# A change to a kernel

A Trainium2 kernel in raw Bass. Each change is traced through the code before it is run; then its result is given, and at the end why.

## The inputs

From the reference program:

~~~python
kernel_name = 'mk_vit_tower_d2_tok_img1024_r4_d8ce14'
~~~

The reference program's inputs, by name, type and shape:

~~~text
x: float32 [16, 3, 96, 96]
L0_tok_W_lin: float32 [256, 768]
L0_tok_b_lin: float32 [256]
L0_tok_class_token: float32 [1, 1, 256]
L0_tok_position_embeddings: float32 [1, 37, 256]
L0_attn_w_q: float32 [256, 1024]
L0_attn_w_k: float32 [256, 1024]
L0_attn_w_v: float32 [256, 1024]
L0_attn_w_o: float32 [1024, 256]
L0_attn_rel_bias_table: float32 [32, 16]
L0_ffn_router_w: float32 [7, 256]
L0_ffn_w_gate: float32 [7, 256, 1024]
L0_ffn_w_up: float32 [7, 256, 1024]
L0_ffn_w_down: float32 [7, 1024, 256]
L0_ffn_sw_gate: float32 [1, 256, 1024]
L0_ffn_sw_up: float32 [1, 256, 1024]
L0_ffn_sw_down: float32 [1, 1024, 256]
L1_attn_W_delta: float32 [256, 256]
L1_attn_b_delta: float32 [256]
L1_attn_W_value: float32 [256, 256]
L1_attn_b_value: float32 [256]
L1_ffn_W_r: float32 [256, 256]
L1_ffn_W_k: float32 [256, 256]
L1_ffn_W_v: float32 [256, 256]
L1_ffn_mu_r: float32 [256]
L1_ffn_mu_k: float32 [256]
~~~

## The kernel

This version passes the check below. Parts that the changes do not touch are left out, as marked.

~~~python
import math
from contextlib import ExitStack
import numpy as np
import concourse.bass as bass
from concourse import mybir
F32 = mybir.dt.float32
F32R = mybir.dt.float32r
ACT = mybir.ActivationFunctionType
ALU = mybir.AluOpType
AX = mybir.AxisListType
P = 128
B = 16
# ... lines 13 to 16 left out
N = B * T
D = 256
KD = D // P
FP = 3 * PATCH * PATCH
KF = FP // P
HEADS = 16
DH = 64
INNER = HEADS * DH
HP = INNER // P
HID = 1024
KH = HID // P
E = 7
NX = E + 1
C = 2
NC = N // C
BC = B // C
NPC = BC * NP
PAIRS = B // 2
# ... lines 35 to 40 stand in the diff
SLOTS = 256
ST = SLOTS // P
W1 = KD * HID
BUCKETS = 32
EPS = 1e-5
MC = [(0, 0), (1, 0), (0, 1), (1, 1)]
# ... lines 47 to 57 stand in the diff
YLAST = E * SLOTS
# ... lines 59 to 65 stand in the diff
            return ctx.enter_context(nc.sbuf_tensor(name, [P, cols], dt))
        def sem(name):
            return ctx.enter_context(nc.semaphore(name))
        ws = sb("w_stage", 3 * W1)
        vreg = sb("v_region", PAIRS * INNER)
        hT = sb("hT", KD * N)
        xnf = sb("xn_f32", KD * NT)
        xc = sb("x_centred", KD * N)
        sq = sb("x_squared", KD * N)
        rstd = sb("rstd", N)
        eps = sb("eps", 1)
# ... lines 77 to 80 left out
        bias = sb("bias_pair", HEADS * T2)
        stat = sb("softmax_stats", 3 * 3 * 8)
        pb = sb("params", PB)
        cb = sb("consts", CB)
        tb = sb("bias_table", HEADS)
        ones = sb("ones_over_d", P)
        zero = sb("zeros", P)
        small = sb("small", 24)
        wh = sb("w_hi", 3 * W1, F32R)
        wl = sb("w_lo", 3 * W1, F32R)
        cr = sb("c_region", 2 * HP * N, F32R)
        xh = sb("xn_hi", KD * NT, F32R)
        xl = sb("xn_lo", KD * NT, F32R)
        ps = ctx.enter_context(nc.psum_tensor("ps", [P, 8, 512], F32))
# ... lines 95 to 108 left out
        G = KD * SLOTS
        r0 = 2 * KH * SLOTS
        def xg(e):
            o = 2 * KH * SLOTS + (e % 2) * 2 * G
            return cr[:, o:o + G], cr[:, o + G:o + 2 * G]
# ... lines 114 to 121 stand in the diff
        rx = TT * D
        xt_f, x_rows = vreg[:, 0:rx], vreg[:, rx:rx + E * G]
        l1_s = vreg[:, rx:rx + L1W]
        cbc = vreg[:, 0:E * N]
# ... lines 126 to 135 stand in the diff
        def last_part(i):
            if i < 4:
                return wh[:, L1AT[i]:L1AT[i] + KD * D], wl[:, L1AT[i]:L1AT[i] + KD * D]
            x_h, x_l = xg(NX)
            return x_h[:, 0:KD * D], x_l[:, 0:KD * D]
        tmp = [vreg[:, o:o + KD * N] for o in [L1W + k * KD * N for k in range(4)] + [0, KD * N]]
# ... lines 142 to 148 stand in the diff
        XT = [(0, 4, 7, 0), (4, 8, 7, 0), (8, 10, 6, 0)]
        assert XT[-1][1] == TT * KD
        LG0, POS0, CNT0 = 0, 48, 96
        count_i = ctx.enter_context(nc.sbuf_tensor("count_i", [P, 1], mybir.dt.int32))
        row_i = ctx.enter_context(nc.sbuf_tensor("row_i", [P, 3 * TT], mybir.dt.uint32))
        s = {n: sem(n) for n in (
            "d_par d_const d_table d_l1 d_out "
            "const_set pad_set mask_set bias_mm bias_ev d_bias tok_hi tok_lo tok_mm cls_set h_ready "
# ... lines 157 to 163 stand in the diff
            "up_lo dn0_hi dn0_lo gu_mm silu_ok gate_mul "
            "weighted cbe_set hid_hi hid_lo dn_mm moe_mm l1_hi l1_lo ra_mm ra_sig "
            "mix_mul mix_ok mix_hi mix_lo mixr_lo rk_mm r_sig k_relu k_sq k_hi k_lo vv_mm gated out_ok out0_ok").split()}
        d_patch = [sem(f"d_patch{i}") for i in range(3)]
        d_w = [sem(f"d_w{i}") for i in range(3)]
        w_hi = [sem(f"w_hi{i}") for i in range(3)]
        w_lo = [sem(f"w_lo{i}") for i in range(3)]
        HALVES = ("g0", "u0", "g1", "u1")
        PARTS = HALVES + ("dn",)
        d_e = {n: sem(f"d_{n}") for n in PARTS}
        hi_e = {n: sem(f"hi_{n}") for n in PARTS}
        lo_e = {n: sem(f"lo_{n}") for n in PARTS}
# ... lines 176 to 178 left out
        def bank(k, cols=512, off=0):
            return ps[:, k, off:off + cols]
        def chunk(a, c, width=N):
            return pat(a, c * NC, [width, KD], [1, NC])
        def piece(a, n, rows=KH):
# ... lines 184 to 190 left out
        def v_bank(pair, n):
            return 2 * (pair % 2) + n if pair < PPC else 2 + n
# ... lines 193 to 201 stand in the diff
            for i in range(3):
                for o, x, n in ((wlin_s, w_lin, KF * D // 3), (patch_s, patches, PW // 3)):
                    sp.dma_start(o[:, i * n:(i + 1) * n], x[:, i * n:(i + 1) * n]).then_inc(d_patch[i], 16)
            sp.dma_start(pb[:], par).then_inc(s["d_par"], 16)
            sp.dma_start(cb[:], const).then_inc(s["d_const"], 16)
            sp.dma_start(tb[0:BUCKETS, :], table).then_inc(s["d_table"], 16)
            def part(p):
                return ws[:, p * W1:(p + 1) * W1]
# ... lines 210 to 217 stand in the diff
            sp.wait_ge(s["mask_set"], 1)
            for b2 in range(2):
                sp.dma_start(pat(bias[b2 * T:(b2 + 1) * T, :], b2 * T, [T2, HEADS], [1, T]),
                             bias_q[0:T, :].rearrange("p (h k) -> p h k", h=HEADS)).then_inc(s["d_bias"], 16)
            sp.dma_start(xrows[0:E * SLOTS, :].rearrange("(p r) n -> p (r n)", p=P).rearrange("p (a b) -> p a b", b=P),
                         pat(zero[:], 0, [0, E * SLOTS * D // P // P], [1, P])).then_inc(s["d_zero"], 16)
            sp.dma_start(yrows[YLAST - SLOTS:YLAST, :].rearrange("(p r) n -> p (r n)", p=P).rearrange("p (a b) -> p a b", b=P),
                         pat(zero[:], 0, [0, SLOTS * D // P // P], [1, P])).then_inc(s["d_zero"], 16)
            sp.dma_start(yrows[ZROW:ZROW + P, :].rearrange("p (a b) -> p a b", b=P),
                         pat(zero[:], 0, [0, D // P], [1, P])).then_inc(s["d_zero"], 16)
            def load(n, e, rows=KH):
                x = e % NX
                if n == "dn":
                    sp.dma_start(piece(ws, n, rows).rearrange("p (k n) -> p k n", k=rows),
                                 w_down[x].rearrange("(k p) n -> p k n", p=P)[:, 0:rows, :]).then_inc(d_e[n], 16)
                else:
                    w, j = (w_gate if n[0] == "g" else w_up), int(n[1])
                    sp.dma_start(piece(ws, n),
                                 w[x].rearrange("(k p) n -> p k n", p=P)[:, :, j * (HID // 2):(j + 1) * (HID // 2)]
                                 ).then_inc(d_e[n], 16)
            def reload(n, e, rows=KH):
# ... lines 239 to 244 stand in the diff
            load("u0", 0)
            load("g1", 0)
            load("u1", 0)
            sp.wait_ge(w_lo[2], 2)
# ... lines 249 to 252 left out
            sp.wait_ge(s["d_rows"], 16 * 2 * TT)
            sp.dma_start(x_rows[:, 0:G].rearrange("p (s n) -> p s n", s=ST),
                         xrows[0:SLOTS, :].rearrange("(s p) n -> p s n", p=P)).then_inc(s["d_x1"], 16)
            sp.dma_start(x_rows[:, G:E * G].rearrange("p (s n) -> p s n", n=D),
                         xrows[SLOTS:E * SLOTS, :].rearrange("(s p) n -> p s n", p=P)).then_inc(s["d_x2"], 16)
# ... lines 258 to 269 left out
            for c in range(C):
                if c == 0:
                    sp.wait_ge(s["out0_ok"], 1)
                else:
                    sp.wait_ge(s["out_ok"], KD)
                sp.dma_start(out.rearrange("(m p) n -> p m n", p=P)[:, :, c * NC:(c + 1) * NC],
                             chunk(tmp[5], c)).then_inc(s["d_out"], 16)
            sp.wait_ge(s["d_out"], 16 * C)
        @block.gpsimd
        def _(pool):
            g = nc.gpsimd
            g.memset(ones[:], 1.0 / D).then_inc(s["const_set"], 1)
            g.memset(zero[:], 0.0).then_inc(s["const_set"], 1)
            g.memset(eps[:], EPS).then_inc(s["const_set"], 1)
            for a in (xnf, xh, xl):
                g.memset(pat(a[:], N, [NT, KD], [1, NT - N]).bitcast(F32), 0.0).then_inc(s["pad_set"], 1)
            g.memset(bias[0:T2, :], MASK).then_inc(s["mask_set"], 1)
            def half_low(n, e):
                pool.wait_ge(hi_e[n], e + 1)
                g.tensor_tensor(piece(wl, n), piece(ws, n), piece(wh, n).bitcast(F32),
                                ALU.subtract).then_inc(lo_e[n], 1)
            def down_low(e, rows=KH):
# ... lines 292 to 300 stand in the diff
                    sc = pat(sreg[0:T2, :], (t % 3) * SC, [T2, 8], [1, T2])
                    g.tensor_tensor(sc, sc, pat(stat[0:T2, :], (t % 3) * 24, [1, 8], [0, T2]),
                                    ALU.subtract).then_inc(s["shifted"], 1)
                if t >= 1:
# ... lines 305 to 307 left out
                    g.tensor_tensor(sc, sc, pat(stat[0:T2, :], (u % 3) * 24 + 16, [1, 8], [0, T2]),
                                    ALU.mult).then_inc(s["normed"], 1)
                if 4 <= t < 8:
                    r = slice(2 * W1 + (t - 4) * W1 // 4, 2 * W1 + (t - 3) * W1 // 4)
                    pool.wait_ge(w_hi[2], 2)
                    w = g.tensor_tensor(wl[:, r], ws[:, r], wh[:, r].bitcast(F32), ALU.subtract)
# ... lines 314 to 324 stand in the diff
                    g.indirect_dma_start(xrows, bass.IndirectOffsetOnAxis(ap=row_i[0:n, k * TT + t:k * TT + t + 1], axis=0),
                                         xt_f[0:n, t * D:(t + 1) * D], None).then_inc(s["d_rows"], 16)
            half_low("u0", 1)
            half_low("u1", 1)
            down_low(1)
            pool.wait_ge(s["count_set"], 1)
# ... lines 331 to 389 left out
            for c in range(C):
                pool.wait_ge(s["mix_hi"], 2 * c + 2)
                g.tensor_tensor(chunk(xl[:], c), chunk(tmp[2], c), chunk(xh[:], c).bitcast(F32),
                                ALU.subtract).then_inc(s["mixr_lo"], 1)
            pool.wait_ge(s["gated"], 1)
            g.tensor_tensor(chunk(tmp[5], 0), chunk(hT[:], 0), chunk(tmp[2], 0), ALU.add).then_inc(s["out0_ok"], 1)
        @block.scalar
        def _(act):
# ... lines 398 to 401 left out
            def w_high(p, n):
                a.activation(wh[:, p * W1:p * W1 + n], ws[:, p * W1:p * W1 + n], ACT.Copy).then_inc(w_hi[p], 1)
            for i in range(3):
                act.wait_ge(d_patch[i], 32)
                for o, x, n in ((wh, wlin_s, KF * D // 3), (patch_h, patch_s, PW // 3)):
# ... lines 407 to 412 stand in the diff
                act.wait_ge(s["ln_xc"], 2 * L + c + 1)
                a.activation(chunk(sq[:], c), chunk(xc[:], c), ACT.Square).then_inc(s["ln_sq"], 1)
# ... lines 415 to 421 stand in the diff
                act.wait_ge(s["ln_xn"], 2 * L + c + 1)
                a.activation(chunk(xh[:], c, NT), chunk(xnf[:], c, NT), ACT.Copy).then_inc(s["ln_hi"], 1)
# ... lines 424 to 432 left out
            act.wait_ge(s["const_set"], 3)
            act.wait_ge(s["pad_set"], 3)
            norm(0)
            def v_evac(pair):
                act.wait_ge(s["v_mm"], 2 * pair + 1)
# ... lines 438 to 447 stand in the diff
                if hp >= 2:
                    act.wait_ge(s["sc_mm"], 2 * hp - 2)
# ... lines 450 to 461 left out
            for t in range(2 * HP + 2):
# ... lines 463 to 472 left out
                if t == 3:
                    act.wait_ge(d_w[2], 32)
# ... lines 475 to 482 left out
                if t >= 2:
                    act.wait_ge(s["ctx_mm"], v + 1)
# ... lines 485 to 491 stand in the diff
            def shared_down_high(i, done):
# ... lines 493 to 504 stand in the diff
            shared_down_high(0, s["dn0_hi"])
            def silu(e, u):
                done = 0 if isinstance(e, int) and e == 0 else e * 16 - BACK
                act.wait_ge(s["gu_mm"], done + (u + 1))
                if not (isinstance(e, int) and e == 0 and u < 2):
                    act.wait_ge(s["gate_mul"], done + (u - 1))
                a.activation(silu_b[:, (u % 2) * NC:(u % 2 + 1) * NC], bank(2 * (u % 2), NC),
                             ACT.Silu).then_inc(s["silu_ok"], 1)
            def shared_high(u):
                act.wait_ge(s["gate_mul"], u + 1)
# ... lines 515 to 518 left out
            def tokens_copy(i):
                n0, n1, b, o = XT[i]
                act.wait_ge(s["xt_mm"], i + 1)
                a.activation(xt_f[:, n0 * P:n1 * P], bank(b, (n1 - n0) * P, o), ACT.Copy).then_inc(s["xt_ok"], 1)
            for u in range(FRONT):
# ... lines 524 to 527 left out
                if u == 1:
                    log_exp_tables()
                    root(1, 1)
                    shared_high(1)
# ... lines 532 to 542 stand in the diff
                act.wait_ge(s["rt_shift"], 1)
                a.activation(ex, ex, ACT.Exp).then_inc(s["rt_exp"], 1)
# ... lines 545 to 661 left out
            for i, (m, c) in enumerate(MC):
                act.wait_ge(s["ra_mm"], 2 * i + 1)
                a.activation(tmp[0][:, m * N + c * NC:m * N + (c + 1) * NC], bank(4 + i, NC), ACT.Sigmoid,
                             bias=pb[:, PB_BD + m:PB_BD + m + 1]).then_inc(s["ra_sig"], 1)
# ... lines 666 to 701 left out
        def _(dve):
            v = nc.vector
            chain = [0]
            def link(ins):
                chain[0] += 1
                ins.then_inc(s["dve_chain"], 1)
                dve.wait_ge(s["dve_chain"], chain[0])
            def sub(o, x, hi):
                return v.tensor_tensor(o, x, hi.bitcast(F32), ALU.subtract)
            def w_low(p, n):
                return sub(wl[:, p * W1:p * W1 + n], ws[:, p * W1:p * W1 + n],
                           wh[:, p * W1:p * W1 + n]).then_inc(w_lo[p], 1)
# ... lines 714 to 718 left out
            dve.wait_ge(w_hi[2], 1)
            w_low(2, W1)
            dve.wait_ge(s["d_par"], 16)
            link(v.tensor_tensor(small[:, 0:KD], pb[:, PB_CLS:PB_CLS + KD],
# ... lines 723 to 728 stand in the diff
                                       in0=bank(4 + i, NPC).rearrange("p (b n) -> p b n", b=BC),
                                       scalar=pb[:, PB_BLIN + m:PB_BLIN + m + 1],
                                       in1=pat(pb[:], PB_POS + m * T + 1, [0, BC], [1, NP]),
# ... lines 732 to 738 stand in the diff
                v.tensor_tensor(chunk(xnf[:], c, NT), chunk(xc[:], c), pat(rstd[:], c * NC, [0, KD], [1, NC]),
                                ALU.mult).then_inc(s["ln_xn"], 1)
            def low(L, c):
                dve.wait_ge(s["ln_hi"], 2 * L + c + 1)
                sub(chunk(xl[:], c, NT), chunk(xnf[:], c, NT), chunk(xh[:], c, NT)).then_inc(s["ln_lo"], 1)
# ... lines 744 to 749 stand in the diff
                    if L == 0 and c == 0:
                        dve.wait_ge(s["bias_mm"], 1)
# ... lines 752 to 756 left out
            def v_evac(pair):
                dve.wait_ge(s["v_mm"], 2 * pair + 2)
# ... lines 759 to 768 stand in the diff
                    hp = t // 2
# ... lines 770 to 773 left out
                    v.tensor_tensor(pat(sc, 0, [PPC * T2, 2], [T2, PPC], [1, T2]),
                                    pat(ps[0:T2, 0, :], 0, [512, 2], [T2, PPC], [1, T2]),
                                    pat(bias[0:T2, :], 2 * hp * T2, [T2, 2], [0, PPC], [1, T2]),
                                    ALU.add).then_inc(s["sc_ev"], 1)
                    dve.wait_ge(s["sc_ev"], t + 1)
                    v.tensor_reduce(stat[0:T2, (t % 3) * 24:(t % 3) * 24 + 8], sc.rearrange("p (g k) -> p g k", g=8),
                                    AX.X, ALU.max).then_inc(s["maxed"], 1)
                if 1 <= t <= 2 * HP:
# ... lines 782 to 784 left out
                    v.tensor_reduce(sm, pat(sreg[0:T2, :], (u % 3) * SC, [T2, 8], [1, T2]),
                                    AX.X, ALU.add).then_inc(s["summed"], 1)
# ... lines 787 to 797 left out
            def piece_low(n, e):
                dve.wait_ge(hi_e[n], e + 1)
                sub(piece(wl, n), piece(ws, n), piece(wh, n)).then_inc(lo_e[n], 1)
            def add_attention(i):
                m, c = MC[i]
                r = slice(m * N + c * NC, m * N + (c + 1) * NC)
                dve.wait_ge(s["wo_mm"], i + 1)
                v.tensor_tensor(hT[:, r], hT[:, r], bank(6 - 2 * c + m, NC), ALU.add).then_inc(s["h_ready"], 1)
            def shared_down_low(i, ready, done):
                h = slice(2 * W1 + i * W1 // 2, 2 * W1 + (i + 1) * W1 // 2)
                dve.wait_ge(ready, 1)
                sub(wl[:, h], ws[:, h], wh[:, h]).then_inc(done, 1)
            add_attention(0)
            add_attention(1)
            piece_low("g0", 0)
            centre(1, 0)
            add_attention(2)
# ... lines 815 to 826 stand in the diff
            def shared_low(u):
                dve.wait_ge(s["hid_hi"], u + 1)
                if u >= 4:
# ... lines 830 to 850 stand in the diff
                                pat(mx5, 0, [1, TT], [0, E]), ALU.subtract).then_inc(s["rt_shift"], 1)
            def token_weights():
                dve.wait_ge(s["rt_exp"], 1)
                link(v.tensor_tensor(ex, ex, selm, ALU.mult))
                link(v.tensor_reduce(sm5, pat(ex, 0, [E, TT], [1, E]), AX.X, ALU.add))
                link(v.reciprocal(sm5, sm5))
# ... lines 857 to 879 stand in the diff
                for k in range(2):
                    w = v.scalar_tensor_tensor(out=pat(pick, k * 35, [E, TT], [1, E]), in0=pat(rank, 0, [E, TT], [1, E]),
                                               scalar=float(k), in1=pat(comb, 0, [8, TT], [1, E]),
                                               op0=ALU.is_equal, op1=ALU.mult)
                link(w)
                v.tensor_reduce(tok_w, pat(pick, 0, [E, 2 * TT], [1, E]), AX.X, ALU.add)
            def add_shared(i, done):
# ... lines 887 to 893 stand in the diff
                if u >= 2:
                    dve.wait_ge(s["hid_hi"], u - 1)
                    dve.wait_ge(s["hid_lo"], u - 1)
                v.tensor_tensor(prod_b[:, r], silu_b[:, r], bank(2 * (u % 2) + 1, NC),
                                ALU.mult).then_inc(s["gate_mul"], 1)
# ... lines 899 to 901 left out
                if u == 1:
                    shared_low(0)
                    normal(1, 1)
# ... lines 905 to 919 stand in the diff
                if u == 10:
                    dve.wait_ge(s["dn_mm"], KH)
                    add_shared(0, s["acc_ok"])
                    add_shared(1, s["acc_ok"])
            def rows_low(e):
# ... lines 925 to 927 left out
                sub(pat(x_l, 0, [SLOTS, KD], [1, SLOTS]), pat(src, 0, [SLOTS, KD], [1, SLOTS]) if e == 1 else src,
                    pat(x_h, 0, [SLOTS, KD], [1, SLOTS])).then_inc(s["g_xl"], 1)
            rows_low(1)
            piece_low("g1", 1)
            def back_mul(i):
# ... lines 933 to 937 left out
                v.tensor_tensor(prod_k[:, r], silu_k[:, r], bank(2 * (i % 2) + 1, NC), ALU.mult).then_inc(s["b_mul"], 1)
# ... lines 939 to 1117 left out
            for c in range(C):
                dve.wait_ge(s["k_relu"], c + 1)
                v.tensor_tensor(chunk(tmp[4], c), chunk(tmp[1], c), chunk(tmp[1], c), ALU.mult).then_inc(s["k_sq"], 1)
                dve.wait_ge(s["k_sq"], c + 1)
                dve.wait_ge(s["k_hi"], c + 1)
                sub(chunk(xk_l, c), chunk(tmp[4], c), chunk(xk_h, c)).then_inc(s["k_lo"], 1)
            dve.wait_ge(s["r_sig"], KD)
            dve.wait_ge(s["vv_mm"], KD)
            v.tensor_tensor(chunk(tmp[2], 0), chunk(tmp[0], 0), pat(bank(4), 0, [512, KD], [1, NC]),
                            ALU.mult).then_inc(s["gated"], 1)
            for m in range(KD):
# ... lines 1129 to 1133 left out
                v.tensor_tensor(tmp[5][:, r], hT[:, r], tmp[2][:, r], ALU.add).then_inc(s["out_ok"], 1)
        @block.tensor
        def _(pe):
            mm = nc.tensor.matmul
            def three(o, a_h, a_l, b_h, b_l, start, stop):
# ... lines 1139 to 1144 stand in the diff
                    w_ = slice(k * D + m * P, k * D + (m + 1) * P)
                    x_ = slice(k * NP * B + c * NPC, k * NP * B + (c + 1) * NPC)
                    w = three(bank(4 + i, NPC), wh[:, w_], wl[:, w_], patch_h[:, x_], patch_l[:, x_],
                              k == 0, k == KF - 1)
                    if k == KF - 1:
                        w.then_inc(s["tok_mm"], 1)
# ... lines 1151 to 1174 stand in the diff
            pe.wait_ge(s["d_table"], 16)
            for k in range(T):
                lhs = cb[0:BUCKETS, CB_OH + T - 1 - k:CB_OH + 2 * T - 1 - k]
# ... lines 1178 to 1181 left out
            def value(pair, n):
# ... lines 1183 to 1185 left out
                if pair not in (0, 1):
                    pe.wait_ge(s["v_ev_act"] if n == 0 else s["v_ev_dve"], pair - held + 1)
# ... lines 1188 to 1192 left out
            pe.wait_ge(s["ln_lo"], 1)
# ... lines 1194 to 1196 left out
            pe.wait_ge(s["ln_lo"], 2)
            def project(hp, c, j):
# ... lines 1199 to 1201 left out
                for k in range(KD):
                    w_ = slice(j * W1 + k * INNER + hp * P, j * W1 + k * INNER + (hp + 1) * P)
                    x_ = slice(k * NT + c * NC, k * NT + (c + 1) * NC)
                    w = three(bank(qk_bank(n) + j, NC), wh[:, w_], wl[:, w_], xh[:, x_], xl[:, x_], k == 0, k == KD - 1)
# ... lines 1206 to 1212 stand in the diff
            def output(m, c, k0, k1):
                for k in range(k0, k1):
# ... lines 1215 to 1222 left out
            for t in range(2 * HP + 2):
                if t < 2 * HP:
# ... lines 1225 to 1229 left out
                    for g in range(8):
                        pair, hd = PPC * half + g // 2, g % 2
# ... lines 1232 to 1263 left out
                if t >= 2:
# ... lines 1265 to 1268 left out
                    for g in range(8):
                        pair, hd = PPC * half + g % 4, g // 4
# ... lines 1271 to 1285 left out
            def gate_up(e, u):
                shared = isinstance(e, int) and e == 0
                c, j = unit(u) if shared else (u // KH, u % KH)
                if not (shared and u < 2):
                    pe.wait_ge(s["gate_mul"], u - 1 if shared else e * 16 + (u - 1 - BACK))
# ... lines 1291 to 1297 left out
            def down(e, u, first=False):
# ... lines 1299 to 1302 left out
                for m in range(KD):
                    w_ = slice(2 * W1 + j * D + m * P, 2 * W1 + j * D + (m + 1) * P)
# ... lines 1305 to 1313 stand in the diff
                w.then_inc(s["rt_mm"], 1)
            def turn_tokens(i):
                n0, n1, b, o = XT[i]
                if i == 1:
                    pe.wait_ge(s["xt_ok"], 1)
                if i == 2:
                    pe.wait_ge(s["count_set"], 1)
                for n in range(n0, n1):
                    t, k = n // KD, n % KD
# ... lines 1323 to 1335 stand in the diff
                    pe.wait_ge(s["d_x1"], 16)
                    pe.wait_ge(s["gate_mul"], FRONT - 1)
                else:
                    pe.wait_ge(s["d_x2"], 16)
                for k in range(KD):
                    for st in range(ST):
                        o = bank(0, P, k * SLOTS + st * P) if e == 1 else bank(4 + k, P, SLOTS + st * P)
                        w = nc.tensor.transpose(o, x_rows[:, (e - 1) * G + st * D + k * P:(e - 1) * G + st * D + (k + 1) * P],
                                                ident)
                w.then_inc(s["xg_mm"], 1)
# ... lines 1346 to 1355 stand in the diff
                if u == KH // 2:
                    half_ready(1, 0)
                if u == KH:
                    pe.wait_ge(s["ln_lo"], 4)
# ... lines 1360 to 1362 left out
                if u == 6:
                    pe.wait_ge(lo_e["dn"], 1)
# ... lines 1365 to 1379 stand in the diff
                for i in range(BACK + 2):
                    if i < BACK:
# ... lines 1382 to 1390 left out
                    if i >= 2:
                        j = i - 2
                        if j == 0:
                            pe.wait_ge(lo_e["dn"], NX + 1)
# ... lines 1395 to 1538 left out
def bucket_onehot():
    rp = 36 - np.arange(100)
    half, exact = BUCKETS // 2, BUCKETS // 4
    a = np.abs(rp)
    far = exact + (np.log(np.maximum(a, 1).astype(np.float32) / np.float32(exact))
                   / np.float32(math.log(128 / exact)) * np.float32(half - exact)).astype(np.int32)
    bucket = (rp > 0) * half + np.where(a < exact, a, np.minimum(far, half - 1))
    oh = np.zeros((P, 100), np.float32)
    for j in range(73):
        oh[bucket[j], j] = 1.0
    return oh
def routing_constants():
    p, f = np.arange(P), np.float32
    return np.concatenate([
        (p[:, None] < p[None, :]).astype(f),
        np.ones((P, P), f),
        (p[:, None] + P * np.arange(TT)[None, :] < N).astype(f),
        np.tile(SLOTS * np.arange(E), (P, TT)).astype(f)], axis=1)
def kernel(**inputs):
# ... lines 1558 to 1568 left out
    tri = np.tile((np.arange(E)[None, :] < np.arange(E)[:, None]).astype(np.float32).reshape(1, -1), (P, 1))
    last = [tiles(x[n].T) for n in ("L1_attn_W_delta", "L1_attn_W_value", "L1_ffn_W_r", "L1_ffn_W_k", "L1_ffn_W_v")]
    arrays = {
# ... lines 1572 to 1585 stand in the diff
    for name, a in arrays.items():
        a = np.ascontiguousarray(a)
# ... lines 1588 to 1593 left out
~~~

## The check

Each version is built for the chip and then run in the instruction-level simulator with its race detector on. The run must end, and the outputs must be finite and agree with the reference within bounds. A version can fail by a data race, a semaphore race, a deadlock, NaN or inf, wrong values, a read of memory that it has not written, or a refusal by the build. The simulator fills memory that was never written with NaN and refuses most reads of bytes that still belong to an earlier tile. The race detector takes semaphore waits and drains, with what follows from them, as order. Queue order serves between TensorE's matmuls and transposes, except in the row-tile case below; on another engine it does not order a compute instruction's write after an earlier compute instruction's read, whatever the distance. It also counts as data races, when nothing orders them, two engines on one PSUM bank and 32-partition quadrant, reads included; two matmuls from different row tiles of one tiling mode into one bank and quadrant; and two Pool instructions in which different Q7 cores both read or both write the same 16 partitions, the cores being counted from each operand's start partition. A wait on an engine's compute instruction covers its earlier compute instructions. Most reads of SBUF or PSUM bytes last written under another tensor's name are refused, padding included.

## Change 1, to the kernel above

~~~diff
--- before.py
+++ after.py
@@ -35,6 +35,7 @@
 PPC = PAIRS // C
 NT = 640
 TT = NT // P
+TA = NC // P
 T2 = 2 * T
 SC = 2 * PPC * T2
 MASK = -1e30
@@ -47,11 +48,12 @@
 PB_POS, PB_CLS, PB_BLIN, PB_BD, PB_BV, PB_MUR, PB_MUK, PB_WR = 0, 74, 76, 78, 80, 82, 84, 86
 PB = PB_WR + KD * E
 CB_ID, CB_TRI, CB_OH = 0, P, P + E * E
-CB = CB_OH + 100
+CB_R = CB_OH + 100
 RB_TRI, RB_ONES = 0, P
 RB_REAL = RB_ONES + P
 RB_BASE = RB_REAL + TT
 RB = RB_BASE + TT * E
+CB = CB_R + RB
 FRONT = 12
 BACK = KH * C - FRONT
 XROWS = E * SLOTS + N
@@ -59,7 +61,7 @@
 ZROW = YLAST + SLOTS
 def pat(a, off, *dims):
     return bass.AP(a.tensor, a.offset + off, [list(a.ap[0])] + [list(d) for d in dims])
-def vit_tower(nc, patches, w_lin, par, const, table, w_q, w_k, w_v, w_o, w_gate, w_up, w_down, w_l1, rconst, out):
+def vit_tower(nc, patches, w_lin, par, const, table, w_q, w_k, w_v, w_o, w_gate, w_up, w_down, w_l1, out):
     ctx = ExitStack()
     with ctx:
         def sb(name, cols, dt=F32):
@@ -114,8 +116,7 @@
         r0 += 4 * G
         bh_h, bh_l = cr[:, r0:r0 + BACK * NC], cr[:, r0 + BACK * NC:r0 + 2 * BACK * NC]
         r0 += 2 * BACK * NC
-        tri_r, one_r, sel_r = cr[:, r0:r0 + P], cr[:, r0 + P:r0 + 2 * P], cr[:, r0 + 2 * P:r0 + 2 * P + 8 * TT]
-        assert r0 + 2 * P + 8 * TT <= 2 * HP * N
+        assert r0 <= 2 * HP * N
         silu_g, prod_g = sreg[:, 0:2 * G], sreg[:, 2 * G:4 * G]
         L1W = 5 * KD * D
         XW = B * (T + 1)
@@ -126,10 +127,9 @@
         y_s = vreg[:, rx + E * G:rx + (E + 2) * G]
         back0, back1 = xt_f, vreg[:, rx + (E + 2) * G:rx + (E + 2) * G + TT * D]
         back2 = vreg[:, rx + (E - 2) * G:rx + (E - 2) * G + TT * D]
-        rc0 = L1W + 4 * KD * N
-        assert rx + (E + 2) * G + TT * D <= rc0 and E * N <= rx + E * G
-        rcb = vreg[:, rc0:rc0 + RB]
-        r1 = rc0 + RB
+        r1 = L1W + 4 * KD * N
+        assert rx + (E + 2) * G + TT * D <= r1 and E * N <= rx + E * G
+        rcb = cb[:, CB_R:CB]
         comb, count = vreg[:, r1:r1 + 40], vreg[:, r1 + 40:r1 + 41]
         row_f, tok_w = vreg[:, r1 + 41:r1 + 56], vreg[:, r1 + 56:r1 + 66]
         L1AT = (HID // 2, HID + HID // 2, W1 + HID // 2, W1 + HID + HID // 2)
@@ -142,7 +142,7 @@
         silu_k, prod_k = ptb[:, 2 * NC:4 * NC], sreg[:, 4 * G:4 * G + 2 * NC]
         silu_b, prod_b, wprod_b = (sreg[:, k * 2 * NC:(k + 1) * 2 * NC] for k in range(3))
         route = sreg[:, 4 * G + 2 * NC:3072]
-        ex = route[:, 0:35]
+        ex, sel = route[:, 0:35], route[:, 265:305]
         bias_q = ptb[:, 0:HEADS * T]
         cbe = ptb[:, 0:N]
         ident = cb[:, CB_ID:CB_ID + P]
@@ -157,7 +157,7 @@
             "ln_mean ln_xc ln_sq ln_var ln_log ln_rs ln_xn ln_hi ln_lo "
             "v_mm v_ev_act v_ev_dve q_mm k_mm q_ev k_ev sc_mm sc_ev maxed shifted expd summed recip normed "
             "pt_mm pt_ev ctx_mm ctx_hi ctx_lo wo_mm "
-            "d_rc d_zero d_rows d_x1 d_x2 xt_mm xt_ok sel_set pos_mm count_set rows_set acc_ok acc1_ok "
+            "d_zero d_rows d_x1 d_x2 xt_mm xt_ok sel_set pos_mm count_set rows_set acc_ok acc1_ok "
             "g_mm g_silu g_mul g_hi g_lo xg_mm g_xh g_xl g_y y_ok r_scaled mixed z_ok t_mm "
             "b_mm b_silu b_mul b_hi b_lo b_dn "
             "rt_mm rt_shift rt_exp dve_chain comb_set cb_mm cb_ev "
@@ -193,9 +193,11 @@
         def qk_bank(n):
             return 4 if n == 1 else 6
         def var_bank(L, c):
-            return 6 + c if L == 1 else 4 + 2 * c
+            if L == 1:
+                return bank(6, NC, P * c)
+            return bank(4 + 2 * c, NC)
         def mean_bank(L, c):
-            return 7 if L == 1 and c == 1 else 2 * c
+            return bank(6, NC, P) if L == 1 and c == 1 else bank(2 * c, NC)
         block = ctx.enter_context(nc.Block())
         @block.sync
         def _(sp):
@@ -210,8 +212,8 @@
             def rows(w, k):
                 return w.rearrange("(k p) n -> p k n", p=P)
             sp.dma_start(part(2).rearrange("p (k n) -> p k n", k=KD), rows(w_v, KD)).then_inc(d_w[2], 16)
+            sp.dma_start(part(1).rearrange("p (k n) -> p k n", k=KD), rows(w_k, KD)).then_inc(d_w[1], 16)
             sp.dma_start(part(0).rearrange("p (k n) -> p k n", k=KD), rows(w_q, KD)).then_inc(d_w[0], 16)
-            sp.dma_start(part(1).rearrange("p (k n) -> p k n", k=KD), rows(w_k, KD)).then_inc(d_w[1], 16)
             sp.wait_ge(w_lo[2], 1)
             sp.dma_start(part(2).rearrange("p (k n) -> p k n", k=HP), rows(w_o, HP)).then_inc(d_w[2], 16)
             sp.wait_ge(s["bias_ev"], 2)
@@ -239,6 +241,7 @@
                 sp.wait_ge(lo_e[n], e)
                 load(n, e, rows)
             sp.wait_ge(w_lo[0], 1)
+            sp.wait_ge(s["up_lo"], 2)
             load("g0", 0)
             sp.wait_ge(w_lo[1], 1)
             sp.wait_ge(s["up_lo"], 1)
@@ -292,9 +295,10 @@
                 pool.wait_ge(hi_e["dn"], e + 1)
                 g.tensor_tensor(piece(wl, "dn", rows), piece(ws, "dn", rows), piece(wh, "dn", rows).bitcast(F32),
                                 ALU.subtract).then_inc(lo_e["dn"], 1)
-            r = slice(W1 + W1 // 2, 2 * W1)
-            pool.wait_ge(w_hi[1], 1)
-            g.tensor_tensor(wl[:, r], ws[:, r], wh[:, r].bitcast(F32), ALU.subtract).then_inc(s["up_lo"], 1)
+            for p in (1, 0):
+                r = slice(p * W1 + W1 // 2, (p + 1) * W1)
+                pool.wait_ge(w_hi[p], 1)
+                g.tensor_tensor(wl[:, r], ws[:, r], wh[:, r].bitcast(F32), ALU.subtract).then_inc(s["up_lo"], 1)
             for t in range(2 * HP + 1):
                 if t < 2 * HP:
                     pool.wait_ge(s["maxed"], t + 1)
@@ -314,11 +318,16 @@
                     if t == 7:
                         w.then_inc(w_lo[2], 1)
             half_low("u0", 0)
-            pool.wait_ge(s["ln_lo"], 3)
-            half_low("u1", 0)
+            pool.wait_ge(hi_e["u1"], 1)
+            for k in range(KD):
+                if k == 1:
+                    pool.wait_ge(s["gate_mul"], 1)
+                r = slice(W1 + k * HID + HID // 2, W1 + (k + 1) * HID)
+                w = g.tensor_tensor(wl[:, r], ws[:, r], wh[:, r].bitcast(F32), ALU.subtract)
+            w.then_inc(lo_e["u1"], 1)
             pool.wait_ge(s["d_zero"], 48)
-            pool.wait_ge(s["rows_set"], 1)
             for t in range(TT):
+                pool.wait_ge(s["rows_set"], 1 if t < TA else 2)
                 pool.wait_ge(s["xt_ok"], (1, 1, 2, 2, 3)[t])
                 n = tokens(t)
                 for k in range(2):
@@ -407,6 +416,11 @@
                     a.activation(o[:, i * n:(i + 1) * n], x[:, i * n:(i + 1) * n], ACT.Copy).then_inc(s["tok_hi"], 1)
             act.wait_ge(d_w[2], 16)
             w_high(2, W1)
+            act.wait_ge(d_w[1], 16)
+            w_high(1, W1)
+            act.wait_ge(d_w[0], 16)
+            act.wait_ge(s["tok_mm"], 4)
+            w_high(0, W1)
             def preload(func, j):
                 a.activation(small[:, 8 + j:9 + j], eps[:, 0:1], func)
             def square(L, c):
@@ -415,7 +429,7 @@
             def root(L, c):
                 r = rstd[:, c * NC:(c + 1) * NC]
                 act.wait_ge(s["ln_var"], 2 * L + c + 1)
-                a.activation(r, bank(var_bank(L, c), NC), ACT.Ln, bias=eps[:, 0:1]).then_inc(s["ln_log"], 1)
+                a.activation(r, var_bank(L, c), ACT.Ln, bias=eps[:, 0:1]).then_inc(s["ln_log"], 1)
                 act.wait_ge(s["ln_log"], 2 * L + c + 1)
                 a.activation(r, r, ACT.Exp, scale=-0.5).then_inc(s["ln_rs"], 1)
             def high(L, c):
@@ -438,10 +452,6 @@
                 a.activation(v_half(pair, 0), ps[0:T2, v_bank(pair, 0), :], ACT.Copy).then_inc(s["v_ev_act"], 1)
             for pair in range(PPC):
                 v_evac(pair)
-                if pair < 2:
-                    act.wait_ge(d_w[pair], 16)
-                    act.wait_ge(s["tok_mm"], 4)
-                    w_high(pair, W1)
             def q_evac(n):
                 hp, c = n // 2, n % 2
                 act.wait_ge(s["q_mm"], n + 1)
@@ -485,7 +495,6 @@
                     hp, c = v // 2, v % 2
                     a.activation(ctx_h[:, hp * N + c * NC:hp * N + (c + 1) * NC], bank(4 + v % 2, NC),
                                  ACT.Copy).then_inc(s["ctx_hi"], 1)
-            act.dma_start(rcb, rconst).then_inc(s["d_rc"], 16)
             def piece_high(n, e, rows=KH):
                 act.wait_ge(d_e[n], e * 16 + 16)
                 a.activation(piece(wh, n, rows), piece(ws, n, rows), ACT.Copy).then_inc(hi_e[n], 1)
@@ -493,12 +502,10 @@
                 h = slice(2 * W1 + i * W1 // 2, 2 * W1 + (i + 1) * W1 // 2)
                 act.wait_ge(d_e["dn"], 16)
                 a.activation(wh[:, h], ws[:, h], ACT.Copy).then_inc(done, 1)
-            piece_high("g0", 0)
-            piece_high("u0", 0)
+            for n in ("g0", "u0", "u1", "g1"):
+                piece_high(n, 0)
             square(1, 0)
-            piece_high("g1", 0)
             root(1, 0)
-            piece_high("u1", 0)
             high(1, 0)
             preload(ACT.Silu, 7)
             act.wait_ge(s["wo_mm"], 4)
@@ -532,11 +539,12 @@
                     preload(ACT.Silu, 7)
                 if u == 2:
                     high(1, 1)
+                    tokens_copy(0)
                     shared_down_high(1, hi_e["dn"])
                 if u >= 2:
                     shared_high(u)
-                if u in (4, 5, 7):
-                    tokens_copy((4, 5, 7).index(u))
+                if u in (4, 6):
+                    tokens_copy(u // 2 - 1)
                 if u in (7, 8):
                     piece_high(("g0", "u0")[u - 7], 1)
             def weight_exponentials():
@@ -723,6 +731,8 @@
                                  pat(pb[:], PB_POS, [T, KD]), ALU.add))
             v.tensor_copy(pat(hT[:], 0, [N, KD], [T, B]),
                           pat(small[:], 0, [1, KD], [0, B])).then_inc(s["cls_set"], 1)
+            dve.wait_ge(w_hi[1], 1)
+            w_low(1, W1 // 2)
             for i, (m, c) in enumerate(MC):
                 dve.wait_ge(s["tok_mm"], i + 1)
                 v.scalar_tensor_tensor(out=pat(hT[:], m * N + c * NC + 1, [T, BC], [1, NP]),
@@ -732,7 +742,7 @@
                                        op0=ALU.add, op1=ALU.add).then_inc(s["h_ready"], 1)
             def centre(L, c):
                 dve.wait_ge(s["ln_mean"], 2 * L + c + 1)
-                v.tensor_tensor(chunk(xc[:], c), chunk(hT[:], c), pat(bank(mean_bank(L, c)), 0, [0, KD], [1, NC]),
+                v.tensor_tensor(chunk(xc[:], c), chunk(hT[:], c), pat(mean_bank(L, c), 0, [0, KD], [1, NC]),
                                 ALU.subtract).then_inc(s["ln_xc"], 1)
             def normal(L, c):
                 dve.wait_ge(s["ln_rs"], 2 * L + c + 1)
@@ -744,6 +754,9 @@
             def norm(L):
                 centre(L, 0)
                 centre(L, 1)
+                if L == 0:
+                    dve.wait_ge(w_hi[0], 1)
+                    w_low(0, W1 // 2)
                 for c in range(C):
                     normal(L, c)
                     low(L, c)
@@ -759,10 +772,9 @@
                 v.tensor_copy(v_half(pair, 1), ps[0:T2, v_bank(pair, 1), :]).then_inc(s["v_ev_dve"], 1)
             for pair in range(PPC):
                 v_evac(pair)
-                if 1 <= pair < 3:
-                    p = pair - 1
-                    dve.wait_ge(w_hi[p], 1)
-                    w_low(p, W1 // (p + 1))
+            dve.wait_ge(s["d_const"], 16)
+            v.memset(sel, 0.0).then_inc(s["sel_set"], 1)
+            dve.wait_ge(s["sel_set"], 1)
             dve.wait_ge(s["d_bias"], 32)
             for t in range(2 * HP + 3):
                 if t < 2 * HP:
@@ -815,12 +827,6 @@
             piece_low("g1", 0)
             normal(1, 0)
             low(1, 0)
-            add_attention(3)
-            dve.wait_ge(s["d_rc"], 16)
-            v.tensor_copy(tri_r, rcb[:, RB_TRI:RB_TRI + P])
-            v.tensor_copy(one_r, rcb[:, RB_ONES:RB_ONES + P])
-            v.memset(sel_r.bitcast(F32), 0.0).then_inc(s["sel_set"], 1)
-            dve.wait_ge(s["sel_set"], 1)
             gt, eq = sreg[:, 1800:2045], sreg[:, 2045:2290]
             rank, selm, mx5, sm5 = route[:, 40:75], route[:, 75:110], route[:, 110:115], route[:, 115:120]
             rowb, pick, lg = route[:, 120:155], route[:, 155:225], route[:, 225:265]
@@ -830,21 +836,23 @@
                     dve.wait_ge(s["dn_mm"], u - 3)
                 r = slice((u % 4) * NC, (u % 4 + 1) * NC)
                 sub(hid_l[:, r], prod_b[:, (u % 2) * NC:(u % 2 + 1) * NC], hid_h[:, r]).then_inc(s["hid_lo"], 1)
-            jj = ([8, TT], [0, E], [1, E])
-            ee = ([8, TT], [1, E], [0, E])
-            three = ([49, TT], [E, E], [1, E])
-            def rank_experts():
-                dve.wait_ge(s["rt_mm"], 1)
-                link(v.tensor_copy(lg, bank(6, 40, LG0)))
-                link(v.tensor_tensor(pat(gt, 0, *three), pat(lg, 0, *jj), pat(lg, 0, *ee), ALU.is_gt))
-                link(v.tensor_tensor(pat(eq, 0, *three), pat(lg, 0, *jj), pat(lg, 0, *ee), ALU.is_equal))
+            def take_logits(i, t0, t1):
+                dve.wait_ge(s["rt_mm"], i)
+                link(v.tensor_copy(lg[:, t0 * 8:t1 * 8], bank(6, (t1 - t0) * 8, LG0 + t0 * 8)))
+            def rank_experts(t0, t1):
+                n = t1 - t0
+                jj, ee = ([8, n], [0, E], [1, E]), ([8, n], [1, E], [0, E])
+                three = ([49, n], [E, E], [1, E])
+                r = slice(t0 * E, t1 * E)
+                link(v.tensor_tensor(pat(gt, 0, *three), pat(lg, t0 * 8, *jj), pat(lg, t0 * 8, *ee), ALU.is_gt))
+                link(v.tensor_tensor(pat(eq, 0, *three), pat(lg, t0 * 8, *jj), pat(lg, t0 * 8, *ee), ALU.is_equal))
                 link(v.tensor_tensor(pat(eq, 0, *three), pat(eq, 0, *three),
-                                     pat(cb[:], CB_TRI, [0, TT], [E, E], [1, E]), ALU.mult))
-                link(v.tensor_tensor(gt, gt, eq, ALU.add))
-                link(v.tensor_reduce(rank, pat(gt, 0, [E, TT * E], [1, E]), AX.X, ALU.add))
-                link(v.tensor_scalar(selm, rank, 1.5, None, ALU.is_lt))
-                v.tensor_tensor(pat(sel_r, 0, [8, TT], [1, E]), pat(selm, 0, [E, TT], [1, E]),
-                                pat(rcb, RB_REAL, [1, TT], [0, E]), ALU.mult).then_inc(s["sel_set"], 1)
+                                     pat(cb[:], CB_TRI, [0, n], [E, E], [1, E]), ALU.mult))
+                link(v.tensor_tensor(gt[:, 0:n * 49], gt[:, 0:n * 49], eq[:, 0:n * 49], ALU.add))
+                link(v.tensor_reduce(rank[:, r], pat(gt, 0, [E, n * E], [1, E]), AX.X, ALU.add))
+                link(v.tensor_scalar(selm[:, r], rank[:, r], 1.5, None, ALU.is_lt))
+                v.tensor_tensor(pat(sel, t0 * 8, [8, n], [1, E]), pat(selm, t0 * E, [E, n], [1, E]),
+                                pat(rcb, RB_REAL + t0, [1, n], [0, E]), ALU.mult).then_inc(s["sel_set"], 1)
             def shift_logits():
                 link(v.tensor_reduce(mx5, pat(lg, 0, [8, TT], [1, E]), AX.X, ALU.max))
                 v.tensor_tensor(pat(ex, 0, [E, TT], [1, E]), pat(lg, 0, [8, TT], [1, E]),
@@ -857,23 +865,30 @@
                 v.memset(pat(comb, E, [8, TT]), 1.0).then_inc(s["comb_set"], 1)
                 v.tensor_tensor(pat(comb, 0, [8, TT], [1, E]), pat(ex, 0, [E, TT], [1, E]),
                                 pat(sm5, 0, [1, TT], [0, E]), ALU.mult).then_inc(s["comb_set"], 1)
-            def rows():
-                dve.wait_ge(s["pos_mm"], 1)
-                v.tensor_reduce(count, bank(6, E, CNT0), AX.X, ALU.max)
-                link(v.tensor_tensor(pat(rowb, 0, [E, TT], [1, E]), pat(bank(6), POS0, [8, TT], [1, E]),
-                                     pat(rcb, RB_BASE, [E, TT], [1, E]), ALU.add))
+            def rows(i, t0, t1):
+                n = t1 - t0
+                r = slice(t0 * E, t1 * E)
+                dve.wait_ge(s["pos_mm"], i)
+                if t1 == TT:
+                    v.tensor_reduce(count, bank(6, E, CNT0), AX.X, ALU.max)
+                link(v.tensor_tensor(pat(rowb, t0 * E, [E, n], [1, E]), pat(bank(6), POS0 + t0 * 8, [8, n], [1, E]),
+                                     pat(rcb, RB_BASE, [0, n], [1, E]), ALU.add))
                 for k in range(2):
-                    w = v.scalar_tensor_tensor(out=pick[:, k * 35:k * 35 + 35], in0=rank, scalar=float(k), in1=rowb,
-                                               op0=ALU.is_equal, op1=ALU.mult)
+                    w = v.scalar_tensor_tensor(out=pick[:, k * 35 + t0 * E:k * 35 + t1 * E], in0=rank[:, r],
+                                               scalar=float(k), in1=rowb[:, r], op0=ALU.is_equal, op1=ALU.mult)
                 link(w)
-                v.tensor_scalar(pat(rowb, E - 1, [E, TT]), pat(rowb, E - 1, [E, TT]),
-                                float(SLOTS - ZROW), None, ALU.add)
-                link(v.tensor_reduce(row_f[:, 0:2 * TT], pat(pick, 0, [E, 2 * TT], [1, E]), AX.X, ALU.add))
-                v.tensor_copy(row_i[:, 0:2 * TT], row_f[:, 0:2 * TT]).then_inc(s["rows_set"], 1)
-                v.tensor_copy(count_i[:], count).then_inc(s["count_set"], 1)
+                for k in range(2):
+                    w = v.tensor_reduce(row_f[:, k * TT + t0:k * TT + t1],
+                                        pat(pick, k * 35 + t0 * E, [E, n], [1, E]), AX.X, ALU.add)
+                link(w)
+                v.tensor_copy(pat(row_i[:], t0, [TT, 2], [1, n]),
+                              pat(row_f, t0, [TT, 2], [1, n])).then_inc(s["rows_set"], 1)
+                if t1 == TT:
+                    v.tensor_copy(count_i[:], count).then_inc(s["count_set"], 1)
             def late_rows():
                 o = row_f[:, 2 * TT:3 * TT]
-                link(v.tensor_tensor(o, pat(rowb, E - 1, [E, TT]), pat(selm, E - 1, [E, TT]), ALU.mult))
+                link(v.tensor_scalar(o, pat(rowb, E - 1, [E, TT]), float(SLOTS - ZROW), None, ALU.add))
+                link(v.tensor_tensor(o, o, pat(selm, E - 1, [E, TT]), ALU.mult))
                 link(v.tensor_scalar(o, o, float(ZROW), None, ALU.add))
                 v.tensor_copy(row_i[:, 2 * TT:3 * TT], o)
             def choice_weights():
@@ -887,7 +902,9 @@
                 m, c = MC[i]
                 r = slice(m * N + c * NC, m * N + (c + 1) * NC)
                 v.tensor_tensor(hT[:, r], hT[:, r], bank(4 + i, NC), ALU.add).then_inc(done, 1)
-            dve.wait_ge(s["d_const"], 16)
+            take_logits(1, 0, TA)
+            add_attention(3)
+            rank_experts(0, TA)
             for u in range(FRONT):
                 r = slice((u % 2) * NC, (u % 2 + 1) * NC)
                 dve.wait_ge(s["silu_ok"], u + 1)
@@ -905,15 +922,18 @@
                     shared_low(1)
                 if u == 2:
                     low(1, 1)
+                if u == 3:
+                    take_logits(2, TA, TT)
+                    rank_experts(TA, TT)
                 if u >= 2:
                     shared_low(u)
                 if u == 2:
-                    rank_experts()
+                    rows(1, 0, TA)
+                if u == 4:
+                    shared_down_low(1, hi_e["dn"], lo_e["dn"])
+                    rows(2, TA, TT)
+                if u == 5:
                     shift_logits()
-                if u == 3:
-                    shared_down_low(1, hi_e["dn"], lo_e["dn"])
-                if u == 4:
-                    rows()
                     late_rows()
                 if u == 8:
                     piece_low("g0", 1)
@@ -1139,6 +1159,11 @@
                 mm(o, a_h, b_h, start=start, stop=False)
                 mm(o, a_h, b_l, start=False, stop=False)
                 return mm(o, a_l, b_h, start=False, stop=stop)
+            def keep_clock(n):
+                for _ in range(n):
+                    mm(bank(3, P), zero[:], zero[:], start=True, stop=True)
+            pe.wait_ge(s["const_set"], 3)
+            keep_clock(15)
             for k in range(KF):
                 pe.wait_ge(s["tok_lo"], 2 * (k // 2) + 2)
                 for i, (m, c) in enumerate(MC):
@@ -1151,24 +1176,20 @@
             def mean(L, c):
                 pe.wait_ge(s["h_ready"], 4 * L + 2 * c + 2)
                 for k in range(KD):
-                    w = mm(bank(mean_bank(L, c), NC), ones[:], hT[:, k * N + c * NC:k * N + (c + 1) * NC],
+                    w = mm(mean_bank(L, c), ones[:], hT[:, k * N + c * NC:k * N + (c + 1) * NC],
                            start=(k == 0), stop=(k == KD - 1))
                 w.then_inc(s["ln_mean"], 1)
             def variance(L, c):
                 pe.wait_ge(s["ln_sq"], 2 * L + c + 1)
                 for k in range(KD):
-                    w = mm(bank(var_bank(L, c), NC), ones[:], sq[:, k * N + c * NC:k * N + (c + 1) * NC],
+                    w = mm(var_bank(L, c), ones[:], sq[:, k * N + c * NC:k * N + (c + 1) * NC],
                            start=(k == 0), stop=(k == KD - 1))
                 w.then_inc(s["ln_var"], 1)
-            def keep_clock(n):
-                for _ in range(n):
-                    mm(bank(3, P), zero[:], ident, start=True, stop=True)
             def norm(L):
                 mean(L, 0)
                 mean(L, 1)
                 variance(L, 0)
                 variance(L, 1)
-            pe.wait_ge(s["const_set"], 3)
             pe.wait_ge(s["cls_set"], 1)
             norm(0)
             pe.wait_ge(s["d_const"], 16)
@@ -1206,7 +1227,7 @@
                 w.then_inc(s["q_mm"] if j == 0 else s["k_mm"], 1)
             pe.wait_ge(w_lo[0], 1)
             pe.wait_ge(w_lo[1], 1)
-            pe.wait_ge(s["up_lo"], 1)
+            pe.wait_ge(s["up_lo"], 2)
             for c in range(C):
                 for j in range(2):
                     project(0, c, j)
@@ -1305,9 +1326,11 @@
                     w = three(bank(4 + 2 * c + m, NC), wh[:, w_], wl[:, w_], hid_h[:, x_], hid_l[:, x_],
                               first, shared and u == KH - 1)
                 w.then_inc(s["dn_mm"], 1)
-            def logits():
-                pe.wait_ge(s["ln_xn"], 4)
-                for t in range(TT):
+            def logits(t0, t1, normed):
+                pe.wait_ge(s["ln_xn"], normed)
+                if t0 == TA:
+                    pe.wait_ge(s["rows_set"], 1)
+                for t in range(t0, t1):
                     for k in range(KD):
                         w = mm(bank(6, E, LG0 + t * 8), xnf[:, k * NT + t * P:k * NT + (t + 1) * P],
                                pb[:, PB_WR + k * E:PB_WR + (k + 1) * E], start=(k == 0), stop=(k == KD - 1))
@@ -1323,13 +1346,13 @@
                     w = nc.tensor.transpose(bank(b, P, o + (n - n0) * P),
                                             xnf[:, k * NT + t * P:k * NT + (t + 1) * P], ident)
                 w.then_inc(s["xt_mm"], 1)
-            def positions():
-                pe.wait_ge(s["sel_set"], 2)
-                for t in range(TT + 1):
+            def positions(t0, t1, chosen):
+                pe.wait_ge(s["sel_set"], chosen)
+                for t in range(t0, t1):
                     o = bank(6, 8, POS0 + t * 8) if t < TT else bank(6, 8, CNT0)
                     for j in range(min(t + 1, TT)):
-                        w = mm(o, tri_r if j == t else one_r, sel_r[:, j * 8:(j + 1) * 8],
-                               start=(j == 0), stop=(j == min(t, TT - 1)))
+                        w = mm(o, rcb[:, RB_TRI:RB_TRI + P] if j == t else rcb[:, RB_ONES:RB_ONES + P],
+                               sel[:, j * 8:(j + 1) * 8], start=(j == 0), stop=(j == min(t, TT - 1)))
                 w.then_inc(s["pos_mm"], 1)
             def turn_rows(e):
                 if e == 1:
@@ -1346,10 +1369,12 @@
             def half_ready(j, e):
                 pe.wait_ge(lo_e[f"g{j}"], e + 1)
                 pe.wait_ge(lo_e[f"u{j}"], e + 1)
+            logits(0, TA, 3)
             half_ready(0, 0)
             pe.wait_ge(s["ln_lo"], 3)
             gate_up(0, 0)
             mean(1, 1)
+            turn_tokens(0)
             gate_up(0, 1)
             variance(1, 1)
             for u in range(2, FRONT):
@@ -1365,15 +1390,18 @@
                 if u == KH + 2:
                     pe.wait_ge(s["xt_ok"], 3)
                     pe.wait_ge(s["count_set"], 1)
-                if u == 5:
-                    positions()
                 if u == FRONT - 1:
                     turn_rows(1)
                 down(0, u - 2, first=u - 2 in (0, KH))
+                if u == 2:
+                    pe.wait_ge(s["ln_log"], 4)
+                    positions(0, TA, 2)
                 if u == 3:
-                    logits()
-                if u in (4, 5, 7):
-                    turn_tokens((4, 5, 7).index(u))
+                    logits(TA, TT, 4)
+                if u == 4:
+                    positions(TA, TT + 1, 3)
+                if u in (4, 6):
+                    turn_tokens(u // 2 - 1)
             down(0, FRONT - 2)
             down(0, FRONT - 1)
             def back():
@@ -1572,14 +1600,13 @@
         "patches": tiles(im),
         "w_lin": tiles(x["L0_tok_W_lin"].T),
         "par": np.concatenate(per, axis=1),
-        "const": np.concatenate([np.eye(P, dtype=np.float32), tri, bucket_onehot()], axis=1),
+        "const": np.concatenate([np.eye(P, dtype=np.float32), tri, bucket_onehot(), routing_constants()], axis=1),
         "table": x["L0_attn_rel_bias_table"],
         "w_q": x["L0_attn_w_q"], "w_k": x["L0_attn_w_k"], "w_v": x["L0_attn_w_v"], "w_o": x["L0_attn_w_o"],
         "w_gate": np.concatenate([x["L0_ffn_sw_gate"], x["L0_ffn_w_gate"]]),
         "w_up": np.concatenate([x["L0_ffn_sw_up"], x["L0_ffn_w_up"]]),
         "w_down": np.concatenate([x["L0_ffn_sw_down"], x["L0_ffn_w_down"]]),
         "w_l1": np.concatenate(last, axis=1),
-        "rconst": routing_constants(),
     }
     nc = bacc.Bacc("TRN2", target_bir_lowering=False, num_devices=1)
     feed, args = {}, []
~~~

### Trace

1. Hunks in order.
- `TA = NC // P`; routing constants move into `cb` (`rcb = cb[:, CB_R:CB]`); `rconst`, `d_rc`, `tri_r/one_r/sel_r` go; `sel = route[:, 265:305]` is new, F32.
- `var_bank`/`mean_bank` return APs; for L=1 these go to bank 6: var(1,0) offset 0, var(1,1) and mean(1,1) offset 128.
- SP: `w_k` loads before `w_q`; new `up_lo >= 2` before `load("g0", 0)`.
- Pool: upper-half lows for p=1,0 (`up_lo` 1, 2); `half_low("u1",0)` split by k with a `gate_mul` wait; `rows_set` wait per t.
- ACT: `w_high(1)`, `w_high(0)` early; four `piece_high` before `square(1,0)`; `tokens_copy` at u=2,4,6.
- DVE: `w_low(1)`, `w_low(0)` early, half width; `sel` memset before the attention loop; routing split into [0,TA) and [TA,TT); `add_attention(3)` moved.
- PE: `keep_clock(15)` at the start; `logits`, `positions` split; `turn_tokens(0)` after `mean(1,1)`.
- Host: `const` gains the routing constants.

2. Numbers. `PB_CLS = 74 = KD*T` gives T=37, N=592, NC=296, TA=2, TT=5. `bank(6, NC, P)` covers columns 128..424, inside 512. LG0 columns 0..40, POS0 48..88, CNT0 96..104. `route` is 3072-(2048+592)=432 wide, so `sel` ending at 305 fits. `cb` grows by RB = 256+5+35 = 296 floats, about 1.2 KiB; the full SBUF total cannot be formed, lines 77 to 80 are left out.

3. Early weight splits. Does `w_high(1, W1)` lack the `tok_mm` wait safely? `wh` holds `w_lin` over KF*D columns. PATCH is left out. `w_high(2)` already runs with no such wait, and `tok_lo` reaches `2*(k//2)+2` over three parts, so KF=6 and KF*D=1536 < W1=2048: only part 0 overlaps, and `w_high(0)` keeps `tok_mm >= 4`. `w_low(0)` and Pool's p=0 follow `w_hi[0]`. PE waits `w_lo[0]`, `w_lo[1]`, `up_lo >= 2` before `project`. SP waits `up_lo >= 2` before overwriting `ws`. `up_lo` comes from Pool alone in order. Closed by those waits.

4. `keep_clock(15)` reads `zero` after `const_set >= 3`; bank 3 has no earlier user. Plain fp32 operands as before.

5. `sel` memset sits in `route`, from sreg column 2640+265 = 2905. Scores use 3*SC columns; PPC=4, T2=74, SC=592, total 1776. No overlap. `sel_set` counts: memset 1, first rank 2, second rank 3, matching `positions(0,TA,2)` and `positions(TA,TT+1,3)`. All from DVE.

6. Deadlock check, ACT order. `piece_high` g0,u0,u1,g1 wait only on DMAs from SP, which need `w_lo`, `up_lo`. These overwrite `wh` parts 0 and 1 after the attention loop on ACT, whose `ctx_mm` waits cover the projections on PE. Pool k=1 waits `gate_mul >= 1`: DVE u=0 needs `silu_ok` 1, which needs `gate_up(0,0)`, which needs `lo_e["g0"]`, `lo_e["u0"]`, `ln_lo >= 3`; none needs u1. PE needs `lo_e["u1"]` at u=4. No cycle there.

7. Bank 6, first half. `add_attention(i)` reads `bank(6 - 2*c + m)`: i=0 bank 6, i=1 bank 7, i=2 bank 4, i=3 bank 5. variance(1,0) into bank 6 as before. `logits(0,TA,3)` waits `ln_xn >= 3`, from `normal(1,0)`, which waited `ln_rs` 3, which follows ACT's Ln read of bank 6. Ordered. DVE `take_logits(1,0,TA)` waits `rt_mm >= 1` and reads bank 6 columns 0..16, linked. Then `add_attention(3)` raises `h_ready` to 8. `mean(1,1)` waits `h_ready >= 4+2+2 = 8`, so its bank 6 write follows the DVE read. `centre(1,1)` waits `ln_mean` 4; `variance(1,1)` waits `ln_sq` 4, which follows `ln_xc` 4. Chain holds.

8. `turn_tokens(0)` transposes n=0..3 (t=0,1, tokens 0..255, chunk 0) into bank 7. Previous bank 7 reader is `add_attention(1)`, covered by `h_ready`. `xnf` chunk 0 covered by `ln_xn` 3. `logits(0,2)` reads the same tokens, all below 296. ACT `tokens_copy(0)` at u=2 waits `xt_mm` 1; PE `turn_tokens(1)` at u=4 waits `xt_ok` 1 and reads tokens 256..511, covered by `ln_xn >= 4` in `logits(TA,TT,4)` at u=3. Sound.

9. `positions(0,TA,2)` at PE u=2 waits `ln_log >= 4` (ACT's read of var(1,1) done) and `sel_set >= 2`. DVE `rows(1,0,TA)` at u=2 waits `pos_mm` 1, reads bank 6, `link`s, then increments `rows_set` 1. PE `logits(TA,TT,4)` waits `rows_set >= 1` before writing bank 6. Closed by that line.

10. Cycle between DVE u=2/3 and PE? DVE u=2: `gate_mul` 3, `low(1,1)`, `shared_low(2)`, `rows(1)`. PE u=2: gate_up(0,2) needs `gate_mul` 1; `down(0,0)` needs the hidden lows and `dn0_lo` from earlier DVE steps (waits left out); positions. PE u=3: gate_up(0,3) needs `gate_mul` 2, down(0,1), logits needs `rows_set` 1. DVE u=3 needs `silu_ok` 4 (gate_up 3, before logits) and then `rt_mm` 2. PE u=4: gate_up(0,4) needs `gate_mul` 3, down(0,2) needs `shared_low(2)`, positions needs `sel_set` 3 from DVE u=3. DVE u=4: `shared_low(4)` needs `dn_mm` 1; `rows(2)` needs `pos_mm` 2. ACT `root(1,1)` at u=1 needs `variance(1,1)`, issued before. The place of `shared_down_low(0)` is left out. No cycle is seen in the printed lines.

11. Second half of bank 6. `positions(TA,..)` waits `sel_set` 3, which follows the linked `take_logits(2)`. `turn_tokens(2)` at u=6 writes bank 6 columns 0..256 after `count_set`, which follows the reads in `rows(2)`. `down` at u=10 into bank 6 waits `xt_ok` 3 and `count_set`. The interleaved `start=True` groups each finish before the next begins, and only bits are cleared, as the Trainium skill page "PSUM — Partial Sum Buffer" states; data already written stays readable.

12. Same-engine DVE hazards. `gt`, `eq` reuse in the second `rank_experts`: earlier readers are linked, and the final unlinked `sel` write reads `selm`, `rcb` only in columns [0,14). Second pass writes `selm[:, 14:35]`, disjoint. `pick` halves disjoint and linked. In `rows(2)`, `count` is written, covered by the next `link`, then copied. `row_f` copy reads columns below 10; `late_rows` writes 10..15, reads `rowb`, `selm` linked. `choice_weights` later rewrites `pick`, whose readers are linked. `gt` at sreg 1800..2290 now first written right after `low(1,0)`, outside the scores region; `silu_b/prod_b/wprod_b` end at 1776. The first writes of `prod_g` (1024..2048) are left out. Removed `d_const` wait is replaced before the attention loop.

13. Pool scatter. t=0,1 wait `rows_set` 1 and read `row_i` columns t and 5+t, written by `rows(1)`; t=2..4 wait 2. The offsets AP is one column, so `rows(2)` writes disjoint bytes. Pool `u1` lows write `wl` after `hi_e["u1"]`, as `half_low` did.

14. Values. `RB_BASE` with step 0 gives SLOTS*e for every t, as tiled. Positions for t use `sel` tiles j<=t, all written. `late_rows`: (rowb+SLOTS-ZROW)*selm+ZROW, the same formula as before. fp32 0/1 matmuls are exact.

15. Weighing. No unordered pair, cycle or changed value is found in the printed lines. The riskiest new access is `mean(1,1)` writing bank 6 just after DVE's `take_logits(1,...)` reads it, closed by the link and `pe.wait_ge(s["h_ready"], 8)` from the moved `add_attention(3)`. Residual risk lies in SBUF space and unseen waits. The forecast is a pass.

Verdict before the run: it passes the check (chance of passing: 72 in 100).

### Result

The version passed the check. It also gave the right result on a Trainium2 chip.

## Why change 1 passed

A near version failed with a data race:

~~~text
PsumBankConflict: PSUM bank conflict (core 0): DVE READ(ps) and the earlier PE WRITE(ps) both use PSUM bank 6, partitions 0-31, and nothing orders them: the earlier instruction is PE instruction #985 and engine DVE is only synchronized with PE instructions through #961.
Prior Instruction I-3858 :  PE Matmult out=[dt.float32@ps_set+3104:[[4096, 128], [1, 7]]] in=[dt.float32@params_set+93:[[100, 128], [1, 7]], dt.float32@xn_f32_set+1152:[[1280, 128], [1, 128]]] start_tensor_calc=False stop_tensor_calc=True tile_size=(128, 128) tile_position=(0, 0)  update:S[rt_mm]++1
[cut]
~~~

From that version to this one:

~~~diff
--- before.py
+++ after.py
@@ -1329,4 +1329,6 @@
             def logits(t0, t1, normed):
                 pe.wait_ge(s["ln_xn"], normed)
+                if t0 == TA:
+                    pe.wait_ge(s["rows_set"], 1)
                 for t in range(t0, t1):
                     for k in range(KD):
~~~

The split routing makes PE and DVE take turns on PSUM bank 6. The weakest point is between DVE's `rows(1, 0, TA)`, which reads `pat(bank(6), POS0 + t0 * 8, ...)`, and PE's `logits(TA, TT, 4)`, which writes bank 6 next. Its `ln_xn >= 4` wait covers only `normal(1, 1)`, which DVE issues at u == 1, before `rows(1, 0, TA)` at u == 2.

The closing line is `if t0 == TA: pe.wait_ge(s["rows_set"], 1)`. The increment sits on the `row_i` copy, issued after the linked bank 6 read.

The near version lacks that wait. Its prior instruction I-3858 is the last logits matmul: offset 3104 = 6×512 + 32 (t=4), `params_set+93` = PB_WR + E, `xn_f32_set+1152` = NT + 4×128. The DVE read is not printed; the only printed DVE read of bank 6 between `normal(1, 1)` and `take_logits(2, TA, TT)` is the one in `rows(1, 0, TA)`, which waits only for `pos_mm` 1.

The columns are disjoint (48..63 read, 16..39 written, ends excluded). The rule, in the message and in the Trainium skill page "PSUM — Partial Sum Buffer", is that two engines on one bank and quadrant need an order whatever the address. By that page the near version could collide on a chip (not run).

The trace in hindsight. The forecast was right. Step 9 decided it, naming the `rows_set >= 1` wait before PE writes bank 6 again. Step 15 ranked `mean(1,1)` as the riskiest access; the near version's fault lies at step 9's wait.

Step 12 is false in "`gt` at sreg 1800..2290": `gt` is 1800..2045, and `eq` is 2045..2290. It also places the first write of `gt` right after `low(1,0)`, but `take_logits(1, 0, TA)` and `add_attention(3)` come between. The columns [0,14) that it gives for the `sel` write hold for `selm` only; `rcb` is read at `RB_REAL + t0`, columns 256 and 257 in the first pass.

Step 3 inferred KF=6, PATCH being left out. Step 2 left the SBUF total unformed. Steps 6, 10 and 12 rested on left-out PE waits, the place of `shared_down_low(0)` and the `prod_g` writes. The pass settles space and shows no cycle or race there in the simulator; the chip run gave right values.

To carry over. When a PE-to-DVE exchange through one PSUM bank is split into two passes, list every access to that bank in order and find a wait between each DVE or ACT read and the next PE write, even where the columns are disjoint.
